# A change to a kernel

A Trainium2 kernel in Tile for eight cores. Each change is traced through the code before it is run; then its result is given, and at the end why.

## The inputs

From the reference program:

~~~python
kernel_name = 'mk_seq_postln_d1_jaxref_r8_1ee1c7'
~~~

The reference program's inputs, by name, type and shape, before any split over the cores:

~~~text
L0_attn_x: bfloat16 [16, 256, 128]
L0_attn_Wq: bfloat16 [128, 128]
L0_attn_Wk: bfloat16 [128, 128]
L0_attn_Wv: bfloat16 [128, 128]
L0_attn_Wo: bfloat16 [128, 128]
L0_attn_bo: bfloat16 [128]
L0_ffn_ln1_g: bfloat16 [128]
L0_ffn_ln1_b: bfloat16 [128]
L0_ffn_ln2_g: bfloat16 [128]
L0_ffn_ln2_b: bfloat16 [128]
L0_ffn_wq: bfloat16 [128, 128]
L0_ffn_bq: bfloat16 [128]
L0_ffn_wk: bfloat16 [128, 128]
L0_ffn_bk: bfloat16 [128]
L0_ffn_wv: bfloat16 [128, 128]
L0_ffn_bv: bfloat16 [128]
L0_ffn_wo: bfloat16 [128, 128]
L0_ffn_bo: bfloat16 [128]
L0_ffn_gate_w: bfloat16 [128, 8]
L0_ffn_gate_b: bfloat16 [8]
L0_ffn_w1: bfloat16 [8, 128, 512]
L0_ffn_b1: bfloat16 [8, 512]
L0_ffn_w2: bfloat16 [8, 512, 128]
L0_ffn_b2: bfloat16 [8, 128]
~~~

## The kernel

This version passes the check below.

~~~python
import contextlib
import ml_dtypes
import numpy as np
from concourse import mybir
BF = mybir.dt.bfloat16
FH = mybir.dt.float16
F32 = mybir.dt.float32
ACTF = mybir.ActivationFunctionType
ALU = mybir.AluOpType
AX = mybir.AxisListType
P = 128
EPS = 1e-5
SCALE = 8.0 ** -0.5
SHIFT = -32.0
BIG = 1e30
def input_shard_spec():
    return {"L0_attn_x": (("core_a", "core_b", "hbm"), None, None)}
def kernel(tc, ins, outs):
    nc = tc.nc
    a = lambda n: ins["L0_attn_" + n]
    f = lambda n: ins["L0_ffn_" + n]
    out = outs[0]
    with contextlib.ExitStack() as st:
        const = st.enter_context(tc.sbuf_pool(name="const", bufs=1))
        work = st.enter_context(tc.sbuf_pool(name="work", bufs=2))
        ppool = st.enter_context(tc.sbuf_pool(name="ppool", bufs=4))
        midp = st.enter_context(tc.sbuf_pool(name="midp", bufs=4))
        psS = st.enter_context(tc.psum_pool(name="psS", bufs=2))
        psO = st.enter_context(tc.psum_pool(name="psO", bufs=1))
        psG = st.enter_context(tc.psum_pool(name="psG", bufs=2))
        ctab = np.zeros((P, 12), np.float32)
        for p in range(P):
            ctab[p, (p // 8) % 4] = 1.0
        ctab[:, 4:12] = 8.0 - np.arange(8)
        ctab_d = nc.inline_tensor(ctab)
        identb = const.tile([P, P], BF, name="identb")
        identh = const.tile([P, P], FH, name="identh")
        for t in (identb, identh):
            nc.gpsimd.memset(t[:], 0.0)
            nc.gpsimd.affine_select(
                out=t[:], in_=t[:], compare_op=ALU.not_equal, fill=1.0, base=0, pattern=[[-1, P]], channel_multiplier=1
            )
        x_sb = const.tile([P, 4, P], BF, name="x_sb")
        xv = a("x").rearrange("b (c p) d -> p b c d", p=P)
        nc.sync.dma_start(out=x_sb[:, 0:2, :], in_=xv[:, 0])
        W = {}
        for nm, eng in (("Wk", nc.scalar), ("Wq", nc.sync), ("Wv", nc.scalar)):
            W[nm] = const.tile([P, P], BF, name="W_" + nm)
            eng.dma_start(out=W[nm][:], in_=a(nm)[:, :])
        ct = const.tile([P, 12], F32, name="ct")
        nc.sync.dma_start(out=ct[:], in_=ctab_d[:, :])
        hm, ew = ct[:, 0:4], ct[:, 4:12]
        nc.sync.dma_start(out=x_sb[:, 2:4, :], in_=xv[:, 1])
        W["Wo"] = const.tile([P, P], BF, name="W_Wo")
        nc.sync.dma_start(out=W["Wo"][:], in_=a("Wo")[:, :])
        def row_bc(src, n, name, eng):
            t = const.tile([P, n], BF, name=name)
            eng.dma_start(out=t[:], in_=src.rearrange("(o n) -> o n", o=1).broadcast_to([P, n]))
            return t
        bo_bc = row_bc(a("bo"), P, "bo_bc", nc.sync)
        col = {}
        def ld_col(nm):
            col[nm] = const.tile([P, 1], BF, name="c_" + nm)
            nc.sync.dma_start(out=col[nm][:], in_=f(nm).rearrange("(p o) -> p o", o=1))
        ld_col("ln1_g")
        ld_col("ln1_b")
        for nm in ("wk", "wq", "wv", "wo"):
            W[nm] = const.tile([P, P], BF, name="W_" + nm)
            nc.sync.dma_start(out=W[nm][:], in_=f(nm)[:, :])
            if nm == "wk":
                ld_col("bk")
            if nm == "wq":
                ld_col("bq")
        bv_bc = row_bc(f("bv"), P, "bv_bc", nc.sync)
        bof_bc = row_bc(f("bo"), P, "bof_bc", nc.sync)
        ld_col("ln2_g")
        ld_col("ln2_b")
        gb_bc = row_bc(f("gate_b"), 8, "gb_bc", nc.sync)
        gw = const.tile([P, 8], BF, name="gw")
        nc.sync.dma_start(out=gw[:], in_=f("gate_w")[:, :])
        w1 = const.tile([P, 8, 512], BF, name="w1")
        w2 = const.tile([P, 8, 4, P], BF, name="w2")
        b2 = const.tile([P, P], BF, name="b2")
        A = const.tile([P, 8, 4, P], BF, name="A")
        A_src = nc.inline_tensor(np.full((8, 8, 512), -BIG, np.float32).astype(ml_dtypes.bfloat16))
        A_d = nc.dram_tensor("A_d", [8, 8, 512], BF, kind="Internal")
        V = {}
        for L in range(2):
            for b in range(2):
                V[L, b] = const.tile([P, 2, 16, 9], FH, name=f"V{L}{b}")
                nc.gpsimd.memset(V[L, b][:, :, :, 8:9], 1.0)
        mhalf = const.tile([P, 4], F32, name="mhalf")
        nc.gpsimd.memset(mhalf[:], -0.5)
        nc.gpsimd.memset(A[:].rearrange("p e c f -> p (e c f)").bitcast(F32), 0.0)
        nc.gpsimd.memset(b2[:], 0.0)
        nc.sync.dma_start(out=b2[0:8], in_=f("b2")[:, :])
        nc.sync.dma_start(out=A_d[:, :, :], in_=A_src[:, :, :])
        for e in range(8):
            nc.sync.dma_start(out=A_d[e, e], in_=f("b1")[e])
        nc.sync.dma_start(out=A[0:8].rearrange("p e c f -> p (e c f)"), in_=A_d[:, :, :].rearrange("p e f -> p (e f)"))
        for q in range(4):
            nc.sync.dma_start(out=w1[:, 2 * q : 2 * q + 2], in_=f("w1")[2 * q : 2 * q + 2].rearrange("e h f -> h e f"))
            nc.sync.dma_start(
                out=w2[:, 2 * q : 2 * q + 2], in_=f("w2")[2 * q : 2 * q + 2].rearrange("e (c f) h -> f e c h", f=P)
            )
        ohp = []
        for u in range(2):
            t = const.tile([P, P], BF, name=f"ohp{u}")
            nc.gpsimd.memset(t[:], 0.0)
            ohp.append(t)
        mm = lambda o, l, r, start=True, stop=True: nc.tensor.matmul(o, l, r, start=start, stop=stop, skip_group_check=True)
        def qkv(L, b, hT):
            w = (W["Wq"], W["Wk"], W["Wv"]) if L == 0 else (W["wq"], W["wk"], W["wv"])
            QT = work.tile([P, 256], FH, name="QT", tag="QT")
            KT = work.tile([P, 256], FH, name="KT", tag="KT")
            KTm = work.tile([P, 4, 256], FH, name="KTm", tag="KTm")
            ps = psG.tile([P, 2, 256], F32, name="qk", tag="G")
            mm(ps[:, 1], w[1][:], hT[:])
            mm(ps[:, 0], w[0][:], hT[:])
            if L == 0:
                nc.vector.tensor_copy(KT[:], ps[:, 1])
                nc.vector.tensor_copy(QT[:], ps[:, 0])
            else:
                nc.vector.tensor_scalar(KT[:], ps[:, 1], col["bk"][:], None, ALU.add)
                nc.vector.tensor_scalar(QT[:], ps[:, 0], col["bq"][:], None, ALU.add)
            for i in range(4):
                nc.vector.tensor_scalar(KTm[:, i], KT[:], hm[:, i : i + 1], None, ALU.mult)
            pv = psG.tile([P, 2, P], F32, name="vps", tag="G")
            for t in range(2):
                mm(pv[:, t], hT[:, t * P : (t + 1) * P], w[2][:])
            Vt = V[L, b]
            o_ap = Vt[:, :, :, 0:8]
            src = pv[:].rearrange("p t (h d) -> p t h d", d=8)
            if L == 0:
                nc.vector.tensor_copy(o_ap, src)
            else:
                for t in range(2):
                    nc.vector.tensor_tensor(o_ap[:, t], src[:, t], bv_bc[:].rearrange("p (h d) -> p h d", d=8), ALU.add)
            return QT, KTm, Vt
        def normalize(O, nq):
            rec = work.tile([P, nq, 16], F32, name="rec", tag="rec")
            nc.vector.reciprocal(rec[:], O[:, :, :, 8])
            ctx = work.tile([P, nq, P], FH, name="ctx", tag="ctx")
            for t in range(nq):
                nc.vector.tensor_tensor(
                    ctx[:, t].rearrange("p (h d) -> p h d", d=8),
                    O[:, t, :, 0:8],
                    rec[:, t].unsqueeze(2).broadcast_to([P, 16, 8]),
                    ALU.mult,
                )
            return ctx
        def transposed(src, ident, dt, dst, n, evac):
            ps = psG.tile([P, n, P], dt, name="tp", tag="G")
            for t in range(n):
                nc.tensor.transpose(ps[:, t, :], src[:, t, :], ident[:])
            evac(dst, ps[:].rearrange("p t q -> p (t q)"))
        def proj_out(ctx, n, wo):
            ctxT = work.tile([P, n * P], FH, name="ctxT", tag="ctxT")
            transposed(ctx, identh, FH, ctxT, n, lambda d, s: nc.vector.tensor_copy(d[:], s))
            ps = psG.tile([P, n, P], F32, name="po", tag="G")
            for t in range(n):
                mm(ps[:, t], ctxT[:, t * P : (t + 1) * P], wo[:])
            return ps
        def ln_stats(y, n):
            mv = work.tile([P, n, 2], F32, name="mv", tag="mv")
            for t in range(n):
                bn = work.tile([P, 6], F32, name="bn", tag="bn")
                nc.vector.bn_stats(bn[:], y[:, t])
                nc.vector.bn_aggr(mv[:, t], bn[:])
            return mv
        def attention1(b, QT, KTm, Vt):
            O = psO.tile([P, 2, 16, 9], F32, name="O", tag="O")
            for i in range(4):
                for pr in range(2):
                    S = psS.tile([P, 2, 512], F32, name="S", tag="S")
                    for kt in range(2):
                        q0 = kt * P
                        n = 256 - q0
                        for jj in range(2):
                            j = 2 * pr + jj
                            r = slice(32 * j, 32 * j + 32)
                            mm(S[:, jj, kt * 256 : kt * 256 + n], KTm[r, i, kt * P : (kt + 1) * P], QT[r, q0:256])
                    Pt = ppool.tile([P, 2, 512], BF, name="Pt", tag="Pt")
                    nc.scalar.activation(Pt[:, :, 0:384], S[:, :, 0:384], ACTF.Exp, scale=SCALE)
                    v = Pt[:].rearrange("p h (k q) -> p h k q", k=2)[:, :, :, 0:P]
                    nc.gpsimd.affine_select(
                        out=v, in_=v, compare_op=ALU.is_ge, fill=0.0, base=0,
                        pattern=[[0, 2], [0, 2], [1, P]], channel_multiplier=-1,
                    )
                    for jj in range(2):
                        h = 4 * (2 * pr + jj) + i
                        mm(O[:, 0, h], Pt[:, jj, 0:P], Vt[:, 0, h])
                        mm(O[:, 1, h], Pt[:, jj, P : 2 * P], Vt[:, 0, h], stop=False)
                        mm(O[:, 1, h], Pt[:, jj, 256:384], Vt[:, 1, h], start=False)
            return normalize(O, 2)
        def attention2(b, qt, QT, KTm, Vt):
            O = psO.tile([P, 1, 16, 9], F32, name="O", tag="O")
            for ip in range(2):
                for pr in range(2):
                    S = psS.tile([P, 2, 2, 2, P], F32, name="S", tag="S")
                    for ii in range(2):
                        for kt in range(2):
                            for jj in range(2):
                                j = 2 * pr + jj
                                r = slice(32 * j, 32 * j + 32)
                                mm(
                                    S[:, jj, ii, kt],
                                    KTm[r, 2 * ip + ii, kt * P : (kt + 1) * P],
                                    QT[r, qt * P : (qt + 1) * P],
                                )
                    Pt = ppool.tile([P, 2, 2, 2, P], BF, name="Pt", tag="Pt")
                    nc.scalar.activation(Pt[:], S[:], ACTF.Exp, scale=SCALE, bias=SHIFT)
                    for jj in range(2):
                        for ii in range(2):
                            h = 4 * (2 * pr + jj) + 2 * ip + ii
                            mm(O[:, 0, h], Pt[:, jj, ii, 0], Vt[:, 0, h], stop=False)
                            mm(O[:, 0, h], Pt[:, jj, ii, 1], Vt[:, 1, h], start=False)
            return normalize(O, 1)
        xb = const.tile([P, 4, P], F32, name="xb")
        x1s, x1bs, Q2 = [None] * 2, [None] * 2, [None] * 2
        def stage_a(b):
            xT = work.tile([P, 256], BF, name="xT", tag="xT")
            transposed(x_sb[:, 2 * b : 2 * b + 2], identb, BF, xT, 2, lambda d, s: nc.vector.tensor_copy(d[:], s))
            r = qkv(0, b, xT)
            nc.gpsimd.tensor_tensor(
                xb[:, 2 * b : 2 * b + 2], x_sb[:, 2 * b : 2 * b + 2], bo_bc[:].unsqueeze(1).broadcast_to([P, 2, P]), ALU.add
            )
            return r
        def stage_c(b, ctx):
            ps = proj_out(ctx, 2, W["Wo"])
            y = work.tile([P, 2, P], F32, name="y", tag="y")
            nc.vector.tensor_tensor(y[:], ps[:], xb[:, 2 * b : 2 * b + 2], ALU.add)
            mv = ln_stats(y, 2)
            r = work.tile([P, 2, 2], F32, name="r", tag="r")
            nc.vector.tensor_scalar(r[:, 1], mv[:, :, 1], 1.0 + EPS, EPS * EPS, ALU.mult, ALU.add)
            nc.gpsimd.tensor_tensor(r[:, 1], r[:, 1], mhalf[:, 0:2], ALU.pow)
            nc.vector.tensor_scalar(r[:, 0], mv[:, :, 1], EPS, None, ALU.add)
            xh = work.tile([P, 2, P], FH, name="xh", tag="xh")
            for t in range(2):
                nc.vector.tensor_scalar(xh[:, t], y[:, t], mv[:, t, 0:1], r[:, 1, t : t + 1], ALU.subtract, ALU.mult)
            hT = work.tile([P, 256], FH, name="hT", tag="hT")
            transposed(
                xh, identh, FH, hT, 2,
                lambda d, s: nc.vector.tensor_scalar(d[:], s, col["ln1_g"][:], col["ln1_b"][:], ALU.mult, ALU.add),
            )
            Q2[b] = qkv(1, b, hT)
            nc.gpsimd.tensor_tensor(r[:, 0], r[:, 0], mhalf[:, 0:2], ALU.pow)
            x1 = const.tile([P, 2, P], F32, name=f"x1_{b}")
            for t in range(2):
                nc.gpsimd.tensor_scalar(x1[:, t], y[:, t], mv[:, t, 0:1], r[:, 0, t : t + 1], ALU.subtract, ALU.mult)
            x1b = const.tile([P, 2, P], F32, name=f"x1b_{b}")
            nc.gpsimd.tensor_tensor(x1b[:], x1[:], bof_bc[:].unsqueeze(1).broadcast_to([P, 2, P]), ALU.add)
            x1s[b], x1bs[b] = x1, x1b
        def rstd(mv):
            r = work.tile([P, 1], F32, name="r2", tag="r2")
            nc.vector.tensor_scalar(r[:], mv[:, 0, 1:2], EPS, None, ALU.add)
            nc.gpsimd.tensor_tensor(r[:], r[:], mhalf[:, 0:1], ALU.pow)
            return r
        def stage_e(b, qt, ctx):
            u = 2 * b + qt
            ps = proj_out(ctx, 1, W["wo"])
            y = work.tile([P, 1, P], F32, name="y2", tag="y2")
            nc.vector.tensor_tensor(y[:, 0], ps[:, 0], x1bs[b][:, qt], ALU.add)
            mv = ln_stats(y, 1)
            r = rstd(mv)
            xh = work.tile([P, 1, P], FH, name="xh2", tag="xh2")
            nc.vector.tensor_scalar(xh[:, 0], y[:, 0], mv[:, 0, 0:1], r[:], ALU.subtract, ALU.mult)
            x12 = const.tile([P, P], F32, name=f"x12{u}")
            nc.gpsimd.tensor_tensor(x12[:], x1s[b][:, qt], y[:, 0], ALU.add)
            hT = const.tile([P, P], FH, name=f"h2T{u}")
            transposed(
                xh, identh, FH, hT, 1,
                lambda d, s: nc.vector.tensor_scalar(d[:], s, col["ln2_g"][:], col["ln2_b"][:], ALU.mult, ALU.add),
            )
            lgp = psG.tile([P, 8], F32, name="lgp", tag="G")
            mm(lgp[:], hT[:], gw[:])
            lg = work.tile([P, 8], F32, name="lg", tag="lg")
            nc.vector.tensor_tensor(lg[:], lgp[:], gb_bc[:], ALU.add)
            mx = work.tile([P, 1], F32, name="mx", tag="mx")
            nc.vector.tensor_reduce(out=mx[:], in_=lg[:], axis=AX.X, op=ALU.max)
            cand = work.tile([P, 8], F32, name="cand", tag="cand")
            nc.vector.scalar_tensor_tensor(cand[:], lg[:], mx[:], ew, ALU.is_ge, ALU.mult)
            mx2 = work.tile([P, 1], F32, name="mx2", tag="mx2")
            nc.vector.tensor_reduce(out=mx2[:], in_=cand[:], axis=AX.X, op=ALU.max)
            nc.vector.tensor_scalar(ohp[u % 2][:, 0:8], cand[:], mx2[:], None, ALU.is_equal)
            ohT = const.tile([P, P], BF, name=f"ohT{u}")
            transposed(ohp[u % 2][:].unsqueeze(1), identb, BF, ohT, 1, lambda d, s: nc.vector.tensor_copy(d[:], s))
            return hT, ohT, x12
        def moe(u, hT, ohT, x12):
            Y = psO.tile([P, P], F32, name="Y", tag="Y")
            last = u == 3
            def fill(z, e):
                for fc in range(4):
                    mm(z[:, fc], w1[:, e, fc * P : (fc + 1) * P], hT[:], start=(fc == 0), stop=False)
                for fc in range(4):
                    mm(z[:, fc], A[:, e, fc], ohT[:], start=False, stop=True)
            def drain(mid, e):
                for fc in range(4):
                    mm(Y[:], mid[:, fc], w2[:, e, fc], start=(e == 0 and fc == 0), stop=False)
            if not last:
                for e in range(8):
                    z = psG.tile([P, 4, P], F32, name="z", tag="G")
                    fill(z, e)
                    mid = midp.tile([P, 4, P], BF, name="mid", tag="mid")
                    if e % 2 == 1:
                        nc.scalar.activation(mid[:], z[:], ACTF.Relu)
                    else:
                        nc.vector.tensor_scalar(mid[:], z[:], 0.0, None, ALU.max)
                    drain(mid, e)
            else:
                for ep in range(4):
                    z = psS.tile([P, 2, 4, P], F32, name="S", tag="S")
                    mids = []
                    for k in range(2):
                        fill(z[:, k], 2 * ep + k)
                        mid = midp.tile([P, 4, P], BF, name="mid", tag="mid")
                        if k == 1:
                            nc.scalar.activation(mid[:], z[:, k], ACTF.Relu)
                        else:
                            nc.vector.tensor_scalar(mid[:], z[:, k], 0.0, None, ALU.max)
                        mids.append(mid)
                    for k in range(2):
                        drain(mids[k], 2 * ep + k)
            mm(Y[:], ohT[:], b2[:], start=False, stop=True)
            y = work.tile([P, 1, P], F32, name="y2", tag="y2")
            nc.vector.tensor_tensor(y[:, 0], Y[:], x12[:], ALU.add)
            mv = ln_stats(y, 1)
            r = rstd(mv)
            o = const.tile([P, P], BF, name=f"o_{u}")
            nc.vector.tensor_scalar(o[:], y[:, 0], mv[:, 0, 0:1], r[:], ALU.subtract, ALU.mult)
            return o
        qs = [stage_a(0), stage_a(1)]
        stage_c(0, attention1(0, *qs[0]))
        stage_c(1, attention1(1, *qs[1]))
        g = []
        for u in range(4):
            b, qt = u // 2, u % 2
            g.append(stage_e(b, qt, attention2(b, qt, *Q2[b])))
        res = [moe(u, *g[u]) for u in range(4)]
        ev = const.tile([P, 4, 8, P], BF, name="ev")
        with tc.collective(replica_groups=[list(range(8))], shared_outs=[ev[:]], sems=4) as cc:
            for u in range(4):
                cc.remote_dma_broadcast_einops(ev[:, u], res[u][:], remote_sem=cc.sems[u], repeat="R p f -> S p R f")
            for u in range(4):
                cc.wait_inc(cc.sems[u], 16, acquire=[ev[:, u]])
        ov = out.rearrange("(r b) (c p) d -> b c p r d", b=2, p=P)
        for u in range(4):
            nc.sync.dma_start(out=ov[u // 2, u % 2], in_=ev[:, u])
~~~

## The check

Each version is built for the chip and then run in the instruction-level simulator with its race detector on. The run must end, and the outputs must be finite and agree with the reference within bounds. A version can fail by a data race, a semaphore race, a deadlock, NaN or inf, wrong values, a read of memory that it has not written, or a refusal by the build. The simulator fills memory that was never written with NaN and refuses most reads of bytes that still belong to an earlier tile. Tile gives a tile its slot at its first write; tiles of one tag take their slots in the order in which the code first writes them, while other ready work may be reordered; a deadlock over slots is found when the kernel is built.

## Change 1, to the kernel above

~~~diff
--- before.py
+++ after.py
@@ -73,6 +73,10 @@
                 ld_col("bq")
         bv_bc = row_bc(f("bv"), P, "bv_bc", nc.sync)
         bof_bc = row_bc(f("bo"), P, "bof_bc", nc.sync)
+        for nm in ("bk", "bq"):
+            t = const.tile([P, 1], F32, name="c32_" + nm)
+            nc.gpsimd.tensor_copy(t[:], col[nm][:])
+            col[nm + "32"] = t
         ld_col("ln2_g")
         ld_col("ln2_b")
         gb_bc = row_bc(f("gate_b"), 8, "gb_bc", nc.sync)
@@ -84,11 +88,18 @@
         A = const.tile([P, 8, 4, P], BF, name="A")
         A_src = nc.inline_tensor(np.full((8, 8, 512), -BIG, np.float32).astype(ml_dtypes.bfloat16))
         A_d = nc.dram_tensor("A_d", [8, 8, 512], BF, kind="Internal")
+        KTq = []
+        for b in range(2):
+            t = const.tile([P, 4, 256], FH, name=f"KTq{b}")
+            nc.gpsimd.memset(t[:].rearrange("p j k -> p (j k)").bitcast(F32), 0.0)
+            KTq.append(t)
         V = {}
         for L in range(2):
             for b in range(2):
                 V[L, b] = const.tile([P, 2, 16, 9], FH, name=f"V{L}{b}")
                 nc.gpsimd.memset(V[L, b][:, :, :, 8:9], 1.0)
+        ones = const.tile([P, P], BF, name="ones")
+        nc.gpsimd.memset(ones[:], 1.0 / P)
         mhalf = const.tile([P, 4], F32, name="mhalf")
         nc.gpsimd.memset(mhalf[:], -0.5)
         nc.gpsimd.memset(A[:].rearrange("p e c f -> p (e c f)").bitcast(F32), 0.0)
@@ -108,23 +119,40 @@
             t = const.tile([P, P], BF, name=f"ohp{u}")
             nc.gpsimd.memset(t[:], 0.0)
             ohp.append(t)
-        mm = lambda o, l, r, start=True, stop=True: nc.tensor.matmul(o, l, r, start=start, stop=stop, skip_group_check=True)
+        def mm(o, l, r, start=True, stop=True):
+            nc.tensor.matmul(o, l, r, start=start, stop=stop, skip_group_check=True)
+        def transposed(src, ident, dt, dst, n, evac):
+            ps = psG.tile([P, n, P], dt, name="tp", tag="G")
+            for t in range(n):
+                nc.tensor.transpose(ps[:, t, :], src[:, t, :], ident[:])
+            evac(dst, ps[:].rearrange("p t q -> p (t q)"))
         def qkv(L, b, hT):
             w = (W["Wq"], W["Wk"], W["Wv"]) if L == 0 else (W["wq"], W["wk"], W["wv"])
             QT = work.tile([P, 256], FH, name="QT", tag="QT")
-            KT = work.tile([P, 256], FH, name="KT", tag="KT")
-            KTm = work.tile([P, 4, 256], FH, name="KTm", tag="KTm")
+            QTm = work.tile([P, 4, 256], FH, name="QTm", tag="QTm")
             ps = psG.tile([P, 2, 256], F32, name="qk", tag="G")
+            mm(ps[:, 0], w[0][:], hT[:])
             mm(ps[:, 1], w[1][:], hT[:])
-            mm(ps[:, 0], w[0][:], hT[:])
-            if L == 0:
-                nc.vector.tensor_copy(KT[:], ps[:, 1])
+            quad = [slice(32 * j, 32 * j + 32) for j in range(4)]
+            if L == 0 and b == 0:
                 nc.vector.tensor_copy(QT[:], ps[:, 0])
+                for j in range(4):
+                    nc.scalar.activation(KTq[b][quad[j], j], ps[quad[j], 1], ACTF.Copy)
+                for i in range(4):
+                    nc.vector.tensor_scalar(QTm[:, i], QT[:], hm[:, i : i + 1], None, ALU.mult)
             else:
-                nc.vector.tensor_scalar(KT[:], ps[:, 1], col["bk"][:], None, ALU.add)
-                nc.vector.tensor_scalar(QT[:], ps[:, 0], col["bq"][:], None, ALU.add)
-            for i in range(4):
-                nc.vector.tensor_scalar(KTm[:, i], KT[:], hm[:, i : i + 1], None, ALU.mult)
+                KT = work.tile([P, 256], FH, name="KT", tag="KT")
+                if L == 0:
+                    nc.vector.tensor_copy(QT[:], ps[:, 0])
+                    nc.vector.tensor_copy(KT[:], ps[:, 1])
+                else:
+                    nc.scalar.activation(QT[:], ps[:, 0], ACTF.Identity, bias=col["bq32"][:])
+                    nc.vector.tensor_scalar(KT[:], ps[:, 1], col["bk"][:], None, ALU.add)
+                nc.vector.tensor_copy(KTq[b][quad[0], 0], KT[quad[0]])
+                for i in range(4):
+                    nc.vector.tensor_scalar(QTm[:, i], QT[:], hm[:, i : i + 1], None, ALU.mult)
+                for j in range(1, 4):
+                    nc.vector.tensor_copy(KTq[b][quad[j], j], KT[quad[j]])
             pv = psG.tile([P, 2, P], F32, name="vps", tag="G")
             for t in range(2):
                 mm(pv[:, t], hT[:, t * P : (t + 1) * P], w[2][:])
@@ -136,7 +164,7 @@
             else:
                 for t in range(2):
                     nc.vector.tensor_tensor(o_ap[:, t], src[:, t], bv_bc[:].rearrange("p (h d) -> p h d", d=8), ALU.add)
-            return QT, KTm, Vt
+            return QTm, KTq[b], Vt
         def normalize(O, nq):
             rec = work.tile([P, nq, 16], F32, name="rec", tag="rec")
             nc.vector.reciprocal(rec[:], O[:, :, :, 8])
@@ -149,17 +177,15 @@
                     ALU.mult,
                 )
             return ctx
-        def transposed(src, ident, dt, dst, n, evac):
-            ps = psG.tile([P, n, P], dt, name="tp", tag="G")
-            for t in range(n):
-                nc.tensor.transpose(ps[:, t, :], src[:, t, :], ident[:])
-            evac(dst, ps[:].rearrange("p t q -> p (t q)"))
-        def proj_out(ctx, n, wo):
+        def proj_out(ctx, n, wo, res, bias):
             ctxT = work.tile([P, n * P], FH, name="ctxT", tag="ctxT")
             transposed(ctx, identh, FH, ctxT, n, lambda d, s: nc.vector.tensor_copy(d[:], s))
             ps = psG.tile([P, n, P], F32, name="po", tag="G")
             for t in range(n):
-                mm(ps[:, t], ctxT[:, t * P : (t + 1) * P], wo[:])
+                mm(ps[:, t], *res(t), start=(t == 0), stop=False)
+                mm(ps[:, t], ones[:], bias[:], start=False, stop=False)
+            for t in range(n):
+                mm(ps[:, t], ctxT[:, t * P : (t + 1) * P], wo[:], start=False)
             return ps
         def ln_stats(y, n):
             mv = work.tile([P, n, 2], F32, name="mv", tag="mv")
@@ -168,114 +194,95 @@
                 nc.vector.bn_stats(bn[:], y[:, t])
                 nc.vector.bn_aggr(mv[:, t], bn[:])
             return mv
-        def attention1(b, QT, KTm, Vt):
+        def attention1(b, QTm, KTq, Vt):
             O = psO.tile([P, 2, 16, 9], F32, name="O", tag="O")
-            for i in range(4):
-                for pr in range(2):
-                    S = psS.tile([P, 2, 512], F32, name="S", tag="S")
-                    for kt in range(2):
-                        q0 = kt * P
-                        n = 256 - q0
-                        for jj in range(2):
-                            j = 2 * pr + jj
-                            r = slice(32 * j, 32 * j + 32)
-                            mm(S[:, jj, kt * 256 : kt * 256 + n], KTm[r, i, kt * P : (kt + 1) * P], QT[r, q0:256])
-                    Pt = ppool.tile([P, 2, 512], BF, name="Pt", tag="Pt")
-                    nc.scalar.activation(Pt[:, :, 0:384], S[:, :, 0:384], ACTF.Exp, scale=SCALE)
-                    v = Pt[:].rearrange("p h (k q) -> p h k q", k=2)[:, :, :, 0:P]
+            for j in range(4):
+                for ip in range(2):
+                    i = 2 * ip
+                    S = psS.tile([P, 1024], F32, name="S", tag="S")
+                    k0, k1 = KTq[:, j, 0:P], KTq[:, j, P : 2 * P]
+                    mm(S[:, 0:128], k0, QTm[:, i, 128:256])
+                    mm(S[:, 128:384], k0, QTm[:, i : i + 2, 0:128])
+                    mm(S[:, 384:512], k0, QTm[:, i + 1, 128:256])
+                    mm(S[:, 512:768], k1, QTm[:, i : i + 2, 128:256])
+                    Pt = ppool.tile([P, 8, 128], BF, name="Pt", tag="Pt")
+                    nc.scalar.activation(Pt[:, 0:6], S[:, 0:768].rearrange("p (c q) -> p c q", q=P), ACTF.Exp, scale=SCALE)
+                    v = Pt[:, 1:7].rearrange("p (k r) q -> p k r q", k=2)[:, :, 0:2]
                     nc.gpsimd.affine_select(
                         out=v, in_=v, compare_op=ALU.is_ge, fill=0.0, base=0,
                         pattern=[[0, 2], [0, 2], [1, P]], channel_multiplier=-1,
                     )
-                    for jj in range(2):
-                        h = 4 * (2 * pr + jj) + i
-                        mm(O[:, 0, h], Pt[:, jj, 0:P], Vt[:, 0, h])
-                        mm(O[:, 1, h], Pt[:, jj, P : 2 * P], Vt[:, 0, h], stop=False)
-                        mm(O[:, 1, h], Pt[:, jj, 256:384], Vt[:, 1, h], start=False)
+                    for ii in range(2):
+                        h = 4 * j + i + ii
+                        mm(O[:, 1, h], Pt[:, 3 * ii], Vt[:, 0, h], stop=False)
+                        mm(O[:, 0, h], Pt[:, 1 + ii], Vt[:, 0, h])
+                        mm(O[:, 1, h], Pt[:, 4 + ii], Vt[:, 1, h], start=False)
             return normalize(O, 2)
-        def attention2(b, qt, QT, KTm, Vt):
+        def attention2(b, qt, QTm, KTq, Vt):
             O = psO.tile([P, 1, 16, 9], F32, name="O", tag="O")
-            for ip in range(2):
-                for pr in range(2):
-                    S = psS.tile([P, 2, 2, 2, P], F32, name="S", tag="S")
-                    for ii in range(2):
-                        for kt in range(2):
-                            for jj in range(2):
-                                j = 2 * pr + jj
-                                r = slice(32 * j, 32 * j + 32)
-                                mm(
-                                    S[:, jj, ii, kt],
-                                    KTm[r, 2 * ip + ii, kt * P : (kt + 1) * P],
-                                    QT[r, qt * P : (qt + 1) * P],
-                                )
-                    Pt = ppool.tile([P, 2, 2, 2, P], BF, name="Pt", tag="Pt")
-                    nc.scalar.activation(Pt[:], S[:], ACTF.Exp, scale=SCALE, bias=SHIFT)
-                    for jj in range(2):
-                        for ii in range(2):
-                            h = 4 * (2 * pr + jj) + 2 * ip + ii
-                            mm(O[:, 0, h], Pt[:, jj, ii, 0], Vt[:, 0, h], stop=False)
-                            mm(O[:, 0, h], Pt[:, jj, ii, 1], Vt[:, 1, h], start=False)
+            for j in range(4):
+                S = psS.tile([P, 2, 4, P], F32, name="S", tag="S")
+                for kt in range(2):
+                    mm(S[:, kt], KTq[:, j, kt * P : (kt + 1) * P], QTm[:, :, qt * P : (qt + 1) * P])
+                Pt = ppool.tile([P, 2, 4, P], BF, name="Pt", tag="Pt")
+                nc.scalar.activation(Pt[:], S[:], ACTF.Exp, scale=SCALE, bias=SHIFT)
+                for i in range(4):
+                    h = 4 * j + i
+                    mm(O[:, 0, h], Pt[:, 0, i], Vt[:, 0, h], stop=False)
+                    mm(O[:, 0, h], Pt[:, 1, i], Vt[:, 1, h], start=False)
             return normalize(O, 1)
-        xb = const.tile([P, 4, P], F32, name="xb")
-        x1s, x1bs, Q2 = [None] * 2, [None] * 2, [None] * 2
+        x1s, Q2 = [None] * 2, [None] * 2
         def stage_a(b):
             xT = work.tile([P, 256], BF, name="xT", tag="xT")
             transposed(x_sb[:, 2 * b : 2 * b + 2], identb, BF, xT, 2, lambda d, s: nc.vector.tensor_copy(d[:], s))
-            r = qkv(0, b, xT)
-            nc.gpsimd.tensor_tensor(
-                xb[:, 2 * b : 2 * b + 2], x_sb[:, 2 * b : 2 * b + 2], bo_bc[:].unsqueeze(1).broadcast_to([P, 2, P]), ALU.add
-            )
-            return r
+            return qkv(0, b, xT)
         def stage_c(b, ctx):
-            ps = proj_out(ctx, 2, W["Wo"])
-            y = work.tile([P, 2, P], F32, name="y", tag="y")
-            nc.vector.tensor_tensor(y[:], ps[:], xb[:, 2 * b : 2 * b + 2], ALU.add)
-            mv = ln_stats(y, 2)
-            r = work.tile([P, 2, 2], F32, name="r", tag="r")
-            nc.vector.tensor_scalar(r[:, 1], mv[:, :, 1], 1.0 + EPS, EPS * EPS, ALU.mult, ALU.add)
-            nc.gpsimd.tensor_tensor(r[:, 1], r[:, 1], mhalf[:, 0:2], ALU.pow)
-            nc.vector.tensor_scalar(r[:, 0], mv[:, :, 1], EPS, None, ALU.add)
+            ps = proj_out(ctx, 2, W["Wo"], lambda t: (identb[:], x_sb[:, 2 * b + t]), bo_bc)
+            mv = ln_stats(ps, 2)
+            q = work.tile([P, 2], F32, name="q", tag="q")
+            nc.vector.tensor_scalar(q[:], mv[:, :, 1], 1.0 + EPS, EPS * EPS, ALU.mult, ALU.add)
+            r = work.tile([P, 2], F32, name="r", tag="r")
+            nc.gpsimd.tensor_tensor(r[:], q[:], mhalf[:, 0:2], ALU.pow)
             xh = work.tile([P, 2, P], FH, name="xh", tag="xh")
             for t in range(2):
-                nc.vector.tensor_scalar(xh[:, t], y[:, t], mv[:, t, 0:1], r[:, 1, t : t + 1], ALU.subtract, ALU.mult)
+                nc.vector.tensor_scalar(xh[:, t], ps[:, t], mv[:, t, 0:1], r[:, t : t + 1], ALU.subtract, ALU.mult)
             hT = work.tile([P, 256], FH, name="hT", tag="hT")
             transposed(
                 xh, identh, FH, hT, 2,
                 lambda d, s: nc.vector.tensor_scalar(d[:], s, col["ln1_g"][:], col["ln1_b"][:], ALU.mult, ALU.add),
             )
             Q2[b] = qkv(1, b, hT)
-            nc.gpsimd.tensor_tensor(r[:, 0], r[:, 0], mhalf[:, 0:2], ALU.pow)
-            x1 = const.tile([P, 2, P], F32, name=f"x1_{b}")
+            return mv, q, r, xh
+        def stage_c2(b, mv, q, r, xh):
+            r0 = work.tile([P, 2], F32, name="r0", tag="r0")
+            nc.gpsimd.scalar_tensor_tensor(r0[:], mv[:, :, 1], EPS, mhalf[:, 0:2], ALU.add, ALU.pow)
+            nc.vector.tensor_tensor(r[:], r[:], q[:], ALU.mult)
+            nc.vector.tensor_tensor(r0[:], r0[:], r[:], ALU.mult)
+            x1 = const.tile([P, 2, P], FH, name=f"x1_{b}")
             for t in range(2):
-                nc.gpsimd.tensor_scalar(x1[:, t], y[:, t], mv[:, t, 0:1], r[:, 0, t : t + 1], ALU.subtract, ALU.mult)
-            x1b = const.tile([P, 2, P], F32, name=f"x1b_{b}")
-            nc.gpsimd.tensor_tensor(x1b[:], x1[:], bof_bc[:].unsqueeze(1).broadcast_to([P, 2, P]), ALU.add)
-            x1s[b], x1bs[b] = x1, x1b
+                nc.vector.tensor_scalar(x1[:, t], xh[:, t], r0[:, t : t + 1], None, ALU.mult)
+            x1s[b] = x1
         def rstd(mv):
             r = work.tile([P, 1], F32, name="r2", tag="r2")
-            nc.vector.tensor_scalar(r[:], mv[:, 0, 1:2], EPS, None, ALU.add)
-            nc.gpsimd.tensor_tensor(r[:], r[:], mhalf[:, 0:1], ALU.pow)
+            nc.gpsimd.scalar_tensor_tensor(r[:], mv[:, 0, 1:2], EPS, mhalf[:, 0:1], ALU.add, ALU.pow)
             return r
         def stage_e(b, qt, ctx):
             u = 2 * b + qt
-            ps = proj_out(ctx, 1, W["wo"])
-            y = work.tile([P, 1, P], F32, name="y2", tag="y2")
-            nc.vector.tensor_tensor(y[:, 0], ps[:, 0], x1bs[b][:, qt], ALU.add)
-            mv = ln_stats(y, 1)
+            ps = proj_out(ctx, 1, W["wo"], lambda t: (identh[:], x1s[b][:, qt]), bof_bc)
+            mv = ln_stats(ps, 1)
             r = rstd(mv)
             xh = work.tile([P, 1, P], FH, name="xh2", tag="xh2")
-            nc.vector.tensor_scalar(xh[:, 0], y[:, 0], mv[:, 0, 0:1], r[:], ALU.subtract, ALU.mult)
-            x12 = const.tile([P, P], F32, name=f"x12{u}")
-            nc.gpsimd.tensor_tensor(x12[:], x1s[b][:, qt], y[:, 0], ALU.add)
+            nc.vector.tensor_scalar(xh[:, 0], ps[:, 0], mv[:, 0, 0:1], r[:], ALU.subtract, ALU.mult)
+            x12 = const.tile([P, P], FH, name=f"x12{u}")
+            nc.vector.tensor_tensor(x12[:], ps[:, 0], x1s[b][:, qt], ALU.add)
             hT = const.tile([P, P], FH, name=f"h2T{u}")
             transposed(
                 xh, identh, FH, hT, 1,
                 lambda d, s: nc.vector.tensor_scalar(d[:], s, col["ln2_g"][:], col["ln2_b"][:], ALU.mult, ALU.add),
             )
-            lgp = psG.tile([P, 8], F32, name="lgp", tag="G")
-            mm(lgp[:], hT[:], gw[:])
-            lg = work.tile([P, 8], F32, name="lg", tag="lg")
-            nc.vector.tensor_tensor(lg[:], lgp[:], gb_bc[:], ALU.add)
+            lg = psG.tile([P, 8], F32, name="lgp", tag="G")
+            mm(lg[:], ones[:], gb_bc[:], stop=False)
+            mm(lg[:], hT[:], gw[:], start=False)
             mx = work.tile([P, 1], F32, name="mx", tag="mx")
             nc.vector.tensor_reduce(out=mx[:], in_=lg[:], axis=AX.X, op=ALU.max)
             cand = work.tile([P, 8], F32, name="cand", tag="cand")
@@ -286,9 +293,15 @@
             ohT = const.tile([P, P], BF, name=f"ohT{u}")
             transposed(ohp[u % 2][:].unsqueeze(1), identb, BF, ohT, 1, lambda d, s: nc.vector.tensor_copy(d[:], s))
             return hT, ohT, x12
+        def relu(mid, z, act):
+            if act:
+                nc.scalar.activation(mid, z, ACTF.Relu)
+            else:
+                nc.vector.tensor_scalar(mid, z, 0.0, None, ALU.max)
         def moe(u, hT, ohT, x12):
             Y = psO.tile([P, P], F32, name="Y", tag="Y")
-            last = u == 3
+            mm(Y[:], identh[:], x12[:], stop=False)
+            mm(Y[:], ohT[:], b2[:], start=False, stop=False)
             def fill(z, e):
                 for fc in range(4):
                     mm(z[:, fc], w1[:, e, fc * P : (fc + 1) * P], hT[:], start=(fc == 0), stop=False)
@@ -296,46 +309,38 @@
                     mm(z[:, fc], A[:, e, fc], ohT[:], start=False, stop=True)
             def drain(mid, e):
                 for fc in range(4):
-                    mm(Y[:], mid[:, fc], w2[:, e, fc], start=(e == 0 and fc == 0), stop=False)
-            if not last:
-                for e in range(8):
-                    z = psG.tile([P, 4, P], F32, name="z", tag="G")
-                    fill(z, e)
+                    mm(Y[:], mid[:, fc], w2[:, e, fc], start=False, stop=(e == 7 and fc == 3))
+            for ep in range(4):
+                if u >= 2:
+                    z2 = psS.tile([P, 2, 4, P], F32, name="z", tag="S")
+                    zs = [z2[:, 0], z2[:, 1]]
+                else:
+                    zs = [psG.tile([P, 4, P], F32, name="z", tag="G")[:] for _ in range(2)]
+                mids = []
+                for k in range(2):
+                    fill(zs[k], 2 * ep + k)
                     mid = midp.tile([P, 4, P], BF, name="mid", tag="mid")
-                    if e % 2 == 1:
-                        nc.scalar.activation(mid[:], z[:], ACTF.Relu)
-                    else:
-                        nc.vector.tensor_scalar(mid[:], z[:], 0.0, None, ALU.max)
-                    drain(mid, e)
-            else:
-                for ep in range(4):
-                    z = psS.tile([P, 2, 4, P], F32, name="S", tag="S")
-                    mids = []
-                    for k in range(2):
-                        fill(z[:, k], 2 * ep + k)
-                        mid = midp.tile([P, 4, P], BF, name="mid", tag="mid")
-                        if k == 1:
-                            nc.scalar.activation(mid[:], z[:, k], ACTF.Relu)
-                        else:
-                            nc.vector.tensor_scalar(mid[:], z[:, k], 0.0, None, ALU.max)
-                        mids.append(mid)
-                    for k in range(2):
-                        drain(mids[k], 2 * ep + k)
-            mm(Y[:], ohT[:], b2[:], start=False, stop=True)
-            y = work.tile([P, 1, P], F32, name="y2", tag="y2")
-            nc.vector.tensor_tensor(y[:, 0], Y[:], x12[:], ALU.add)
-            mv = ln_stats(y, 1)
+                    relu(mid[:], zs[k], k == 1)
+                    mids.append(mid)
+                for k in range(2):
+                    drain(mids[k], 2 * ep + k)
+            mv = ln_stats(Y[:].unsqueeze(1), 1)
             r = rstd(mv)
             o = const.tile([P, P], BF, name=f"o_{u}")
-            nc.vector.tensor_scalar(o[:], y[:, 0], mv[:, 0, 0:1], r[:], ALU.subtract, ALU.mult)
+            nc.vector.tensor_scalar(o[:], Y[:], mv[:, 0, 0:1], r[:], ALU.subtract, ALU.mult)
             return o
         qs = [stage_a(0), stage_a(1)]
-        stage_c(0, attention1(0, *qs[0]))
-        stage_c(1, attention1(1, *qs[1]))
+        c0 = stage_c(0, attention1(0, *qs[0]))
+        ctx1 = attention1(1, *qs[1])
+        stage_c2(0, *c0)
+        c1 = stage_c(1, ctx1)
         g = []
         for u in range(4):
             b, qt = u // 2, u % 2
-            g.append(stage_e(b, qt, attention2(b, qt, *Q2[b])))
+            ctx = attention2(b, qt, *Q2[b])
+            g.append(stage_e(b, qt, ctx))
+            if u == 0:
+                stage_c2(1, *c1)
         res = [moe(u, *g[u]) for u in range(4)]
         ev = const.tile([P, 4, 8, P], BF, name="ev")
         with tc.collective(replica_groups=[list(range(8))], shared_outs=[ev[:]], sems=4) as cc:
~~~

### Trace

1. The diff, hunk by hunk.
- `c32_bk` and `c32_bq`: two const F32 columns, copied on GpSimd from BF columns.
- `KTq0` and `KTq1`: const [128,4,256] FH, zeroed. `ones`: [128,128] BF of 1/128.
- `qkv`: the head mask moves from K to Q (`QTm`), K goes into quadrant blocks of `KTq[b]`, and some copies move to ScalarE.
- `proj_out`: residual and bias become matmuls into the `po` bank (tag G).
- `attention1`: new chunk layout in S (tag S, 4 KiB, two banks), new Pt chunks, and a new order of the three matmuls into `O`.
- `attention2`: loops over j with full-partition contraction.
- `stage_c`, `stage_c2`, `stage_e`: `y` and `xb` go; PSUM is read directly; x1 and x12 become FH.
- `moe`: x12 and b2 open the Y group; z uses tag S for u >= 2. The schedule interleaves `stage_c2`.

2. New constants. `ld_col("bk")` and `ld_col("bq")` run in the weight loop, before `nc.gpsimd.tensor_copy(t[:], col[nm][:])`, so the names exist and the bytes are loaded. `ones` holds 1/128, exact in BF; `bo_bc` repeats one row on 128 partitions, so `ones.T @ bo_bc` gives bo on every row. Closed.

3. `qkv`. For L=0, b=0, ScalarE copies `ps[quad[j], 1]` to `KTq[b][quad[j], j]`; source and destination both start at 32j. Is everything outside the quadrant defined? `nc.gpsimd.memset(t[:]...bitcast(F32), 0.0)` covers all 4*256 halves. The other calls write the same four blocks from KT, and the L=1 call overwrites the same blocks, after `attention1(b)` in program order; Tile records that write-after-read. Contracting 128 partitions of `KTq[:, j]` (nonzero on quadrant j) with `QTm[:, i]` (nonzero where (p//8)%4 == i) leaves the 8 rows of head 4j+i. Closed.

4. Slots of `QTm` (bufs=2). Writes come in order: L0 b0, L0 b1, L1 b0, L1 b1. The third waits for `attention1(0)`, traced earlier; the fourth for `attention1(1)`, also earlier. The last two live through `attention2`. No cycle.

5. S in `attention1`, j=0, ip=0, i=0. Columns written: 0:128 (head i, q1, k0), 128:384 (i and i+1, q0, k0), 384:512 (i+1, q1, k0), 512:768 (i and i+1, q1, k1). No matmul crosses column 512, so each stays in one bank. The exp reads 0:768, all written. The output of the second is [128,256] against a moving [128,2,128]; the element counts agree, and the Trainium skill does not say that the shapes must be spelled alike.
The mask view `Pt[:, 1:7]` with k=2 and r=3, restricted to `0:2`, names chunks 1, 2, 4, 5: precisely the diagonal blocks. Chunk 6 is excluded and chunk 3 is not masked, as wanted. For j=3, ip=1, the heads are 14 and 15. Closed.

6. Matmuls into O. The tile is `[P, 2, 16, 9]` F32, 2*16*9*4 = 1152 bytes, so both query halves and all heads share one 2 KiB bank. The code is
`mm(O[:, 1, h], Pt[:, 3 * ii], Vt[:, 0, h], stop=False)`
`mm(O[:, 0, h], Pt[:, 1 + ii], Vt[:, 0, h])`
`mm(O[:, 1, h], Pt[:, 4 + ii], Vt[:, 1, h], start=False)`.
The helper's default is `start=True`, so the first and second both open a group. Does the second disturb the first? The Trainium skill's PSUM page states that a first matmul clears the written bits of the whole 2 KiB bank over the quadrants it writes, leaving data, and that a matmul without the flag overwrites where the bit is clear.
For h=0: the first writes columns 144..152 of O and sets their bits. The second, at columns 0..8, clears the bank's bits and sets only 0..8. The third finds bits 144..152 clear and overwrites. The k0 contribution is lost. For h=1 (ii=1), and for h=15 in the last trip, the same three flags repeat. In the old order the opening and the accumulation of `O[:, 1, h]` were adjacent, with no start between.

7. Could the clear be narrower than the bank in this check? `fill` sets `start=(fc == 0)` only and writes fc 1..3 with `start=False` onto a reused bank; those columns come out right only if the fc=0 start clears bits beyond its own 128 columns. The simulator follows written bits. TensorE matmuls also run in program order, so nothing reorders the second behind the third in a given queue as written. `skip_group_check=True` keeps the group check off this. The finding stands.

8. Effect. Queries 128..255 of every head attend only to keys 128..255. The count column (index 8 of V, equal to 1.0) is overwritten likewise, so `nc.vector.reciprocal` sees only the k1 sum. That sum contains at least the diagonal key's exp, so it is positive: the result is finite but renormalized over half of the causal window or less. For query 128 the output is just V of key 128, not an average over 129 keys. This feeds the residual, LN1, K and V of layer 2 (hence all queries of the batch), and the top-1 routing, where a changed maximum selects another bias row.

9. `proj_out`, n=2: po is one bank. Only t=0 starts; t=1 finds clear bits and overwrites, then the bias and ctx matmuls accumulate. No other start falls in that bank before the last. Correct. In stage_e n=1, same. `lg`: `ones` starts, `hT` accumulates; correct.

10. `attention2`: `S[:, kt]` is 4*128 F32, one bank each. The O pair for each h is adjacent, start then `start=False`; correct.

11. `stage_c2`: r = q^-0.5, times q gives q^0.5; times r0 and xh gives (y-mean)*(var+EPS)^-0.5. mv slots: mv of stage_c(1) is read in `stage_c2(1, *c1)` placed after u=0, before stage_e of u=1 needs its slot. `scalar_tensor_tensor` on GpSimd reads SBUF mv only, so no PSUM operand. VectorE's `x12` and `cand` each take one PSUM tensor input. Closed.

12. `moe`: Y opens with x12, and every later matmul has `start=False`; z lies in other banks. PSUM: psS 2*2 banks, psO tags O and Y, psG 2, eight in all. The paired z tiles in tag G are both evacuated before the next pair. Closed.

13. Weighing: the only fault found is step 6, certain on every schedule, since its flags and order are fixed on TensorE. It raises no error and yields finite numbers. Half of each sequence's first attention is computed from the wrong keys, so a miss against the reference is expected. The one remaining doubt is whether the bounds are loose enough to absorb it, which is unlikely given the routing. Forecast: wrong values.

Verdict before the run: it gives wrong values (chance of passing: 5 in 100).

### Result

The version was refused by the build.

~~~text
ValueError: I-556: Engine Pool is invalid for TensorScalarPtr instruction. Must be DVE. A scalar_tensor_tensor runs only on the Vector engine (DVE), and the compiler refuses the program. Use nc.vector.scalar_tensor_tensor
~~~

## Trying a fix

The message says that `scalar_tensor_tensor` is invalid on Pool and runs only on the Vector engine. The change set this off at two places: `r0` in `stage_c2` and `r` in `rstd`, each with `nc.gpsimd.scalar_tensor_tensor`. Each must yield `(var + EPS) ** -0.5`. A repair needs a legal add and power; VectorE `tensor_scalar` followed by Pool `tensor_tensor` with `ALU.pow` is the pair the passing kernel used. Step 6 found a second fault, hidden by the refusal: the `O[:, 0, h]` start clears the bits of `O[:, 1, h]` before its second matmul. That start must go: the `O[:, 1, h]` start has just cleared the whole bank, so `start=False` overwrites there and the later matmul adds. The new order of the three matmuls stays.

~~~diff
--- before.py
+++ after.py
@@ -216,5 +216,5 @@
                         h = 4 * j + i + ii
                         mm(O[:, 1, h], Pt[:, 3 * ii], Vt[:, 0, h], stop=False)
-                        mm(O[:, 0, h], Pt[:, 1 + ii], Vt[:, 0, h])
+                        mm(O[:, 0, h], Pt[:, 1 + ii], Vt[:, 0, h], start=False)
                         mm(O[:, 1, h], Pt[:, 4 + ii], Vt[:, 1, h], start=False)
             return normalize(O, 2)
@@ -256,5 +256,6 @@
         def stage_c2(b, mv, q, r, xh):
             r0 = work.tile([P, 2], F32, name="r0", tag="r0")
-            nc.gpsimd.scalar_tensor_tensor(r0[:], mv[:, :, 1], EPS, mhalf[:, 0:2], ALU.add, ALU.pow)
+            nc.vector.tensor_scalar(r0[:], mv[:, :, 1], EPS, None, ALU.add)
+            nc.gpsimd.tensor_tensor(r0[:], r0[:], mhalf[:, 0:2], ALU.pow)
             nc.vector.tensor_tensor(r[:], r[:], q[:], ALU.mult)
             nc.vector.tensor_tensor(r0[:], r0[:], r[:], ALU.mult)
@@ -265,5 +266,6 @@
         def rstd(mv):
             r = work.tile([P, 1], F32, name="r2", tag="r2")
-            nc.gpsimd.scalar_tensor_tensor(r[:], mv[:, 0, 1:2], EPS, mhalf[:, 0:1], ALU.add, ALU.pow)
+            nc.vector.tensor_scalar(r[:], mv[:, 0, 1:2], EPS, None, ALU.add)
+            nc.gpsimd.tensor_tensor(r[:], r[:], mhalf[:, 0:1], ALU.pow)
             return r
         def stage_e(b, qt, ctx):
~~~

No Pool `scalar_tensor_tensor` remains, and both replacements use instructions already in the passing kernel, with no new tile. Each head now has one start, on `O[:, 1, h]`, so nothing clears its bits before the second addend. A further build refusal is possible, but a pass is likelier. Chance of passing: 77 in 100.

The patched version passed the check.

The pass confirms that the build accepts both split calls and that the values agree. The three hunks ran together, so neither the split nor `start=False` on `O[:, 0, h]` is proven alone, and the patched version was not run on a chip. The patch cures the refused calls for the check; it gives up the fusion of add and power in `stage_c2` and `rstd`, and keeps the new order of the three matmuls.

## Why change 1 failed

The message gives the deciding rule: Pool does not accept the instruction behind `scalar_tensor_tensor`, wherever its operands lie. Before the change, the power ran as a GpSimd `tensor_tensor` after a Vector add, and the only `scalar_tensor_tensor`, for `cand`, was on `nc.vector`.

For `O`, the rule is the one that step 6 takes from the PSUM page. The old order protected it, with no start between the two matmuls into `O[:, 1, h]`.

On a chip. The build refuses this version, so no program exists and nothing reaches a chip.

The trace in hindsight. Step 11 went wrong. It judged "`scalar_tensor_tensor` on GpSimd reads SBUF mv only, so no PSUM operand" and closed there. That tests the memory rule; that Pool accepts the instruction at all was assumed. The printed code gave a cue: the GpSimd form was new, while `cand` used the Vector form and the power had its own GpSimd `tensor_tensor`.

Steps 6 to 8 describe a second fault that the refusal hid. The PSUM page supports it, but no run showed its effect, since the patched version mends both faults at once. Step 13's forecast of wrong values falls, because the build refuses first.

To carry over. When a change fuses two instructions into one on GpSimd, check that the engine accepts that instruction before checking its operands' memory; here `scalar_tensor_tensor` is accepted only on `nc.vector`.
